# A change to a kernel

A Trainium2 kernel in raw Bass. Each change is traced through the code before it is run; then its result is given, and at the end why.

## The inputs

From the reference program:

~~~python
kernel_name = 'mk_adj_preln_d1_adj_r2_0b76ef'
_drawn_inputs = setup_inputs
def setup_inputs(seed: int=0):
    np.random.seed(seed)
    _w = jnp.asarray
    def _rec_inputs():
        import jax
        import jax.numpy as jnp
        _gk = jax.random.key(seed)
        x = -0.0005207 + 1.001 * jax.random.normal(jax.random.fold_in(_gk, 1), (4096, 128), jnp.float32)
        _w = (1.0 + jnp.arange(4096, dtype=jnp.float32)) ** (-0.5)
        _w = _w / _w.mean()
        _pij = jnp.clip(0.00195312 * _w[:, None] * _w[None, :], 0.0, 1.0)
        _a = jax.random.uniform(jax.random.fold_in(_gk, 2), (4096, 4096)) < _pij
        adj = _a.astype(jnp.int32)
        return (x, adj)
    x, adj = _rec_inputs()
    def _L0_gnn_setup():
        import jax, jax.numpy as jnp
        import numpy as np
        N, IN_DIM, OUT_DIM = (4096, 128, 128)
        NEG_INF = -1000000000.0
        key = jax.random.key(seed)
        k1, k2, k3, k4 = jax.random.split(key, 4)
        X = jax.random.normal(k1, (N, IN_DIM), dtype=jnp.float32)
        A = jax.random.randint(k2, (N, N), 0, 2).astype(jnp.int32)
        W_fc = jax.random.normal(k3, (IN_DIM, OUT_DIM), dtype=jnp.float32) * (1.0 / np.sqrt(IN_DIM))
        b_fc = jnp.zeros((OUT_DIM,), dtype=jnp.float32)
        w_att = jax.random.normal(k4, (2 * OUT_DIM,), dtype=jnp.float32) * (1.0 / np.sqrt(2 * OUT_DIM))
        b_att = jnp.zeros((), dtype=jnp.float32)
        return {'X': X, 'A': A, 'W_fc': W_fc, 'b_fc': b_fc, 'w_att': w_att, 'b_att': b_att}
    _L0_gnn_all = _L0_gnn_setup()
    _L0_gnn_in = {k: v for k, v in _L0_gnn_all.items() if k in ('W_fc', 'b_fc', 'w_att', 'b_att')}
    del _L0_gnn_all
    return {'x': x, 'adj': adj, 'L0_gnn_W_fc': _L0_gnn_in['W_fc'], 'L0_gnn_b_fc': _L0_gnn_in['b_fc'], 'L0_gnn_w_att': _L0_gnn_in['w_att'], 'L0_gnn_b_att': _L0_gnn_in['b_att']}
def setup_inputs(seed=0):
    import zlib
    import numpy as np
    out = dict(_drawn_inputs(seed))
    spreads = {'L0_gnn_b_fc': (0.0, 0.1)}
    factors = {}
    for name, (base, spread) in spreads.items():
        noise = np.random.default_rng([zlib.crc32(name.encode()), seed]).standard_normal(out[name].shape)
        drawn = base * np.exp(spread * noise) if base else spread * noise
        out[name] = jnp.asarray(drawn.astype(out[name].dtype))
    for name, factor in factors.items():
        out[name] = (out[name] * factor).astype(out[name].dtype)
    return out
~~~

## The kernel

This version passes the check below. Lines that stand in the diff are not repeated here, as marked.

~~~python
from contextlib import ExitStack
import concourse.bass as bass
from concourse import mybir
P = 128
ALU = mybir.AluOpType
ACT = mybir.ActivationFunctionType
BF16 = mybir.dt.bfloat16
F32 = mybir.dt.float32
I32 = mybir.dt.int32
AX_X = mybir.AxisListType.X
RMAX = bass.bass_isa.ReduceOp.max
RADD = bass.bass_isa.ReduceOp.add
SUB = 4
NEG_INF = -1.0e9
EPS = 1.0e-5
MAX_SPREAD = 40.0
LOWEST_SCORE = -9.0e8
def gnn_kernel(nc, x, adj_t, adj, w_fc, w_fc_t, b_fc, w_att, a_att, b_att, out):
    N, D = x.shape
# ... lines 20 to 27 stand in the diff
    with ExitStack() as ctx:
        def sb(name, shape, dt):
# ... lines 30 to 37 stand in the diff
        xc = sb("xc", [P, 2, Q, D], F32)
        hT = sb("hT", [P, 2, Q, P], F32)
        rest = sb("rest", [P, 2, Q, D], F32)
        evac = sb("evac", [P, SUB, GC], F32)
        num = sb("num", [P, SUB, D], F32)
        w_ext = sb("w_ext", [P, E], F32)
        w_t = sb("w_t", [P, D], F32)
        a_sb = sb("a_sb", [P, 2], F32)
        b_row = sb("b_row", [P, D], F32)
# ... lines 47 to 59 stand in the diff
        wr = sb("wr", [P, T], F32)
        dmx = sb("dmx", [P, 1], F32)
        dtop = sb("dtop", [1, 1], F32)
        negD = sb("negD", [P, 1], F32)
        den = sb("den", [P, SUB], F32)
        emp = sb("emp", [P, SUB], F32)
        rden = sb("rden", [P, SUB], F32)
        sneg = sb("sneg", [P, 2], F32)
        snegr = sb("snegr", [P, 2], F32)
        a_row = sb("a_row", [P, 2, D], F32)
        ab = sb("ab", [P, 2, D], F32)
        ba = sb("ba", [P, 2], F32)
        batt = sb("batt", [P, 1], F32)
# ... lines 73 to 84 stand in the diff
        gen_den = sb("gen_den", [P, 1], F32)
        gen_rden = sb("gen_rden", [P, 1], F32)
        d_line = nc.dram_tensor("d_line", [P, T], F32)
        bank = ctx.enter_context(nc.psum_tensor("bank", [P, 8, 512], F32))
        ps_T = [bank[:, i, :] for i in range(2)]
        ps_H = [bank[:, 2 + 2 * i:4 + 2 * i, 0:2 * E] for i in range(2)]
        ps_gen = bank[:, 2, 0:D]
        ps_wa = bank[:, 6, 0:2]
        ps_dmx = bank[0:1, 6, 128:256]
        ps_negD = bank[:, 7, 0:1]
        s_w = sem("s_w")
# ... lines 96 to 101 stand in the diff
        s_wext = sem("s_wext")
        s_dve = sem("s_dve")
        s_stats = sem("s_stats")
        s_xc = sem("s_xc")
        s_T = sem("s_T")
# ... lines 107 to 114 stand in the diff
        s_psD = sem("s_psD")
        s_negD = sem("s_negD")
        s_wt = sem("s_wt")
        s_wr = sem("s_wr")
        s_wparts = sem("s_wparts")
        s_g1 = sem("s_g1")
        s_rest = sem("s_rest")
        s_g2 = sem("s_g2")
        s_g3 = sem("s_g3")
        s_mask = sem("s_mask")
        s_chunk = sem("s_chunk")
# ... lines 126 to 132 stand in the diff
        s_out = sem("s_out")
        s_ab = sem("s_ab")
        s_sneg = sem("s_sneg")
        s_snegr = sem("s_snegr")
        s_flag = sem("s_flag")
        g_d = sem("g_d")
        g_dline = sem("g_dline")
        g_dB = sem("g_dB")
        g_row = sem("g_row")
        g_read = sem("g_read")
        g_dve = sem("g_dve")
        g_score = sem("g_score")
        g_prob = sem("g_prob")
        g_T = sem("g_T")
        g_pT = sem("g_pT")
        g_mm = sem("g_mm")
        g_res = sem("g_res")
        g_out = sem("g_out")
        x_v = x.rearrange("(p t) d -> p t d", p=P)
        out_v = out.rearrange("(p t) d -> p t d", p=P)
        adj_v = adj.rearrange("(p t) j -> p t j", p=P)
        block = ctx.enter_context(nc.Block())
        @block.sync
        def _(sp):
            for k in range(XP):
                sp.dma_start(xs[:, k * Q:(k + 1) * Q, :], x_v[:, k * Q:(k + 1) * Q, :]).then_inc(s_x[k], 16)
                if k == 0:
                    sp.dma_start(w_t[:], w_fc_t).then_inc(s_w, 16)
                    sp.dma_start(a_sb[:], a_att).then_inc(s_w, 16)
                    sp.dma_start(w_ext[:, 0:D], w_fc).then_inc(s_w, 16)
            sp.dma_start(b_row[:], b_fc.partition_broadcast(P)).then_inc(s_b, 16)
            sp.dma_start(a_row[:].rearrange("p c d -> p (c d)"), w_att.partition_broadcast(P)).then_inc(s_ab, 16)
# ... lines 165 to 174 stand in the diff
                sp.wait_ge(g_d, 1)
# ... lines 176 to 182 stand in the diff
                    sp.dma_start(gen_x[:], x_v[:, bass.ds(s, 1), :].rearrange("p o d -> p (o d)")).then_inc(g_row, 16)
                    sp.wait_ge(g_res, s + 1)
                    sp.dma_start(out_v[:, bass.ds(s, 1), :].rearrange("p o d -> p (o d)"), gen_x[:]).then_inc(g_out, 16)
                    sp.wait_ge(g_out, s * 16 + 16)
                    sp.sem_inc(g_read, 1)
# ... lines 188 to 216 stand in the diff
                if k < XP:
# ... lines 218 to 225 stand in the diff
                                   ps_H[(k - 1) % 2]).then_inc(s_HS, 1)
# ... lines 227 to 250 stand in the diff
                with act.Fori(0, T) as s:
                    act.wait_ge(g_score, s + 1)
                    nc.scalar.activation(gen_p, gen_s, ACT.Exp, bias=gen_nmax[:],
                                         accum_out=gen_den[:]).then_inc(g_prob, 1)
                    for k in range(XP):
                        act.wait_ge(g_T, s * XP + k + 1)
                        if k >= 2:
                            act.wait_ge(g_mm, s * XP + k - 1)
                        nc.scalar.copy(hT[:, k % 2].rearrange("p q n -> p (q n)"), ps_T[k % 2]).then_inc(g_pT, 1)
            act.end_ifs()
        @block.vector
        def _(dve):
            chain = [0]
            def link(ins):
                chain[0] += 1
                ins.then_inc(s_dve, 1)
                dve.wait_ge(s_dve, chain[0])
            def means(k):
                dve.wait_ge(s_x[k], 16)
# ... lines 270 to 286 stand in the diff
            nc.vector.memset(den[:], 0.0).then_inc(s_comb, 1)
            nc.vector.memset(emp[:], 0.0).then_inc(s_evac, 1)
            dve.wait_ge(s_wa, 1)
            nc.vector.tensor_copy(w_ext[:, D:E], ps_wa).then_inc(s_wext, 1)
            means(0)
# ... lines 292 to 315 stand in the diff
            dve.wait_ge(s_dmxT, 1)
# ... lines 317 to 342 stand in the diff
                last = nc.vector.tensor_tensor(ab[:, i, :], a_row[:, i, :], b_row[:], ALU.mult)
            link(last)
            link(nc.vector.tensor_reduce(ba[:], ab[:], AX_X, ALU.add))
            link(nc.vector.tensor_tensor(s_full[:], HS[:, :, D], rstd[:], ALU.mult))
            link(nc.vector.tensor_scalar(s_full[:], s_full[:], ba[:, 0:1], None, ALU.add))
            nc.vector.tensor_reduce(sneg[:, 0:1], d0[:], AX_X, ALU.min, negate=True)
            nc.vector.tensor_reduce(sneg[:, 1:2], s_full[:], AX_X, ALU.min, negate=True).then_inc(s_sneg, 1)
            dve.wait_ge(s_snegr, 1)
            link(nc.vector.tensor_scalar(low[:, 0:1], snegr[:, 0:1], negD[:], MAX_SPREAD,
                                         ALU.subtract, ALU.is_le))
            link(nc.vector.tensor_tensor(low[:, 1:2], ba[:, 1:2], batt[:], ALU.add))
            link(nc.vector.tensor_scalar(low[:, 1:2], low[:, 1:2], snegr[:, 0:1], snegr[:, 1:2],
                                         ALU.subtract, ALU.subtract))
            link(nc.vector.scalar_tensor_tensor(out=low[:, 0:1], in0=low[:, 1:2], scalar=LOWEST_SCORE,
                                                in1=low[:, 0:1], op0=ALU.is_ge, op1=ALU.mult))
            nc.vector.tensor_scalar(flag[:], low[:, 0:1], 0.0, None, ALU.is_equal).then_inc(s_flag, 1)
            before_loop = chain[0]
            per_group = 5 + SUB
            def combine(g, base):
                def step(i, ins):
                    ins.then_inc(s_dve, 1)
                    dve.wait_ge(s_dve, base + i)
                dve.wait_ge(s_evac, (g + 1) * SUB + 1)
                step(1, nc.vector.tensor_tensor(num[:], evac[:, :, 0:D], evac[:, :, D:2 * D], ALU.add))
                step(2, nc.vector.tensor_tensor(num[:], num[:], evac[:, :, 2 * D:3 * D], ALU.add))
# ... lines 368 to 399 stand in the diff
                                                          scalar=rstd[:, t:t + 1], in1=b_row[:],
                                                          op0=ALU.mult, op1=ALU.add)
                last.then_inc(g_read, 1)
                dve.wait_ge(g_read, 1)
                dve.wait_ge(g_dB, 16)
                with dve.Fori(0, T) as s:
                    dve.wait_ge(g_row, s * 32 + 32)
                    nc.vector.tensor_scalar(gen_s, gen_d, s_full[:, bass.ds(s, 1)], batt[:],
                                            ALU.add, ALU.add).then_inc(g_dve, 1)
                    dve.wait_ge(g_dve, s * 5 + 1)
                    nc.vector.scalar_tensor_tensor(out=gen_p, in0=gen_adj, scalar=0.0, in1=gen_s,
                                                   op0=ALU.is_gt, op1=ALU.mult).then_inc(g_dve, 1)
                    dve.wait_ge(g_dve, s * 5 + 2)
                    nc.vector.tensor_scalar(gen_s, gen_adj, 0.0, 1.0, ALU.is_gt, ALU.subtract).then_inc(g_dve, 1)
                    dve.wait_ge(g_dve, s * 5 + 3)
                    nc.vector.scalar_tensor_tensor(out=gen_s, in0=gen_s, scalar=-NEG_INF, in1=gen_p,
                                                   op0=ALU.mult, op1=ALU.add).then_inc(g_dve, 1)
                    dve.wait_ge(g_dve, s * 5 + 4)
                    nc.vector.tensor_reduce(gen_nmax[:], gen_s, AX_X, ALU.max, negate=True).then_inc(g_score, 1)
                    dve.wait_ge(g_prob, s + 1)
                    nc.vector.reciprocal(gen_rden[:], gen_den[:]).then_inc(g_dve, 1)
                    dve.wait_ge(g_dve, s * 5 + 5)
                    dve.wait_ge(g_mm, s * XP + XP)
                    nc.vector.scalar_tensor_tensor(out=gen_x[:], in0=ps_gen, scalar=gen_rden[:], in1=gen_x[:],
                                                   op0=ALU.mult, op1=ALU.add).then_inc(g_res, 1)
            dve.end_ifs()
        @block.tensor
        def _(pe):
            pe.wait_ge(s_w, 48)
            nc.tensor.matmul(ps_wa, w_t[:], a_sb[:], start=True, stop=True).then_inc(s_wa, 1)
            pe.wait_ge(s_id, 1)
            pe.wait_ge(s_wext, 1)
            for k in range(XP + 1):
                if k < XP:
                    pe.wait_ge(s_xc, k + 1)
                    if k >= 2:
                        pe.wait_ge(s_hT, k - 1)
                    for q in range(Q):
                        last = nc.tensor.transpose(ps_T[k % 2][:, q * P:(q + 1) * P], xc[:, k % 2, q, :], ident[:])
                    last.then_inc(s_T, 1)
                if k >= 1:
                    j = k - 1
                    pe.wait_ge(s_hT, j + 1)
                    if j >= 2:
                        pe.wait_ge(s_HS, j - 1)
                    for q in range(Q):
                        last = nc.tensor.matmul(ps_H[j % 2][:, q // 2, (q % 2) * E:(q % 2 + 1) * E],
                                                hT[:, j % 2, q, :], w_ext[:], start=True, stop=True)
                    last.then_inc(s_H, 1)
            pe.wait_ge(s_dmx, 1)
            nc.tensor.transpose(ps_dmx, dmx[:], ident[:]).then_inc(s_dmxT, 1)
# ... lines 451 to 471 stand in the diff
                with pe.Fori(0, T) as s:
                    pe.wait_ge(g_prob, s + 1)
                    pe.wait_ge(g_read, s + 1)
                    prob = gen_p.rearrange("m (p t) -> m t p", t=T)
                    for k in range(XP + 1):
                        if k < XP:
                            pe.wait_ge(g_pT, s * XP + k - 1) if k >= 2 else None
                            for q in range(Q):
                                last = nc.tensor.transpose(ps_T[k % 2][:, q * P:(q + 1) * P],
                                                           prob[:, k * Q + q, :], ident[:])
                            last.then_inc(g_T, 1)
                        if k >= 1:
                            j = k - 1
                            pe.wait_ge(g_pT, s * XP + j + 1)
                            for q in range(Q):
                                last = nc.tensor.matmul(ps_gen, hT[:, j % 2, q, :], gen_H[:, j * Q + q, :],
                                                        start=(j == 0 and q == 0), stop=(j == XP - 1 and q == Q - 1))
                            last.then_inc(g_mm, 1)
            pe.end_ifs()
def kernel(x, adj, L0_gnn_W_fc, L0_gnn_b_fc, L0_gnn_w_att, L0_gnn_b_att):
    import numpy as np
    import concourse.bacc as bacc
    from concourse.bass_utils import run_bass_kernel_spmd
    x, adj = np.asarray(x), np.asarray(adj)
    w, b = np.asarray(L0_gnn_W_fc), np.asarray(L0_gnn_b_fc)
    a, b_att = np.asarray(L0_gnn_w_att), np.asarray(L0_gnn_b_att)
    n, d = x.shape
# ... lines 499 to 506 stand in the diff
    }
    nc = bacc.Bacc("TRN2", target_bir_lowering=False, num_devices=1)
    ins = [nc.dram_tensor(k, v.shape, mybir.dt.from_np(v.dtype), kind="ExternalInput").ap() for k, v in arrays.items()]
    out = nc.dram_tensor("out", x.shape, mybir.dt.from_np(x.dtype), kind="ExternalOutput").ap()
    gnn_kernel(nc, *ins, out)
    return run_bass_kernel_spmd(nc, [arrays], core_ids=[0]).results[0]["out"]
~~~

## The check

Each version is built for the chip and then run in the instruction-level simulator with its race detector on. The run must end, and the outputs must be finite and agree with the reference within bounds. A version can fail by a data race, a semaphore race, a deadlock, NaN or inf, wrong values, a read of memory that it has not written, or a refusal by the build. The simulator fills memory that was never written with NaN and refuses most reads of bytes that still belong to an earlier tile.

## Change 1, to the kernel above

~~~diff
--- before.py
+++ after.py
@@ -20,8 +20,8 @@
     T = N // P
     GROUPS, CHUNKS = adj_t.shape[0], adj_t.shape[1]
     Q = T // CHUNKS
-    GW = SUB * P
     XP = T // Q
+    UNITS = [(0, 1), (1, 2), (2, 4)] + [(t, t + Q) for t in range(Q, T, Q)]
     E = D + 2
     GC = 3 * D + 3
     assert D == P and GROUPS * SUB == T and XP == CHUNKS
@@ -30,8 +30,8 @@
             return ctx.enter_context(nc.sbuf_tensor(name, shape, dt))
         def sem(name):
             return ctx.enter_context(nc.semaphore(name))
-        adj_int = sb("adj_int", [P, CHUNKS, Q, GW], I32)
-        mask = sb("mask", [P, CHUNKS, Q, GW], BF16)
+        adj_int = sb("adj_int", [P, CHUNKS, SUB, Q * P], I32)
+        mask = sb("mask", [P, CHUNKS, SUB, Q * P], BF16)
         G = sb("G", [P, T, GC + 1], BF16)
         xs = sb("xs", [P, T, D], F32)
         HS = sb("HS", [P, T, E], F32)
@@ -47,13 +47,16 @@
         ident = sb("ident", [P, P], F32)
         neg1 = sb("neg1", [1, P], F32)
         sumH = sb("sumH", [P, D], F32)
-        partH = sb("partH", [P, D], F32)
+        part = sb("part", [P, Q, D], F32)
+        prod = sb("prod", [P, Q, D], F32)
         stats = sb("stats", [P, T, 6], F32)
-        sum2 = sb("sum2", [P, T], F32)
+        mean = sb("mean", [P, T], F32)
         dm = sb("dm", [P, T], F32)
         var = sb("var", [P, T], F32)
         rstd = sb("rstd", [P, T], F32)
-        expo = sb("expo", [P, T], F32)
+        nhalf = sb("nhalf", [P, T], F32)
+        rsq = sb("rsq", [P, T], F32)
+        seed = sb("seed", [P, T], I32)
         d0 = sb("d0", [P, T], F32)
         wt = sb("wt", [P, T], F32)
         wrest = sb("wrest", [P, T], F32)
@@ -73,12 +76,12 @@
         s_full = sb("s_full", [P, T], F32)
         low = sb("low", [P, 2], F32)
         flag = sb("flag", [P, 1], I32)
-        wide = adj_int[:].rearrange("p c q n -> p (c q n)").rearrange("p (b j) -> p b j", b=4)
+        wide = adj_int[:].rearrange("p c s n -> p (c s n)").rearrange("p (b j) -> p b j", b=4)
         gen_adj = wide[:, 0, :]
         gen_d = wide[:, 1, :].bitcast(F32)
         gen_s = wide[:, 2, :].bitcast(F32)
         gen_p = wide[:, 3, :].bitcast(F32)
-        gen_H = mask[:].rearrange("p c q n -> p (c q n)").bitcast(F32)[:, 0:T * D].rearrange("p (t d) -> p t d", t=T)
+        gen_H = mask[:].rearrange("p c s n -> p (c s n)").bitcast(F32)[:, 0:T * D].rearrange("p (t d) -> p t d", t=T)
         d_full = sb("d_full", [P, T], F32)
         gen_x = sb("gen_x", [P, D], F32)
         gen_nmax = sb("gen_nmax", [P, 1], F32)
@@ -96,6 +99,7 @@
         s_b = sem("s_b")
         s_x = [sem(f"s_x{k}") for k in range(XP)]
         s_adj = [sem(f"s_adj{c}") for c in range(CHUNKS)]
+        s_last = [sem(f"s_last{s}") for s in range(SUB)]
         s_id0 = sem("s_id0")
         s_id = sem("s_id")
         s_wa = sem("s_wa")
@@ -107,8 +111,6 @@
         s_hT = sem("s_hT")
         s_H = sem("s_H")
         s_HS = sem("s_HS")
-        s_var = sem("s_var")
-        s_rstd = sem("s_rstd")
         s_dmx = sem("s_dmx")
         s_dmxT = sem("s_dmxT")
         s_dtop = sem("s_dtop")
@@ -126,7 +128,7 @@
         s_evac = sem("s_evac")
         s_comb = sem("s_comb")
         s_res = sem("s_res")
-        s_partH = sem("s_partH")
+        s_mean = sem("s_mean")
         s_sumH = sem("s_sumH")
         s_pool = sem("s_pool")
         s_xb = sem("s_xb")
@@ -165,10 +167,16 @@
             sp.dma_start(batt[:], b_att.partition_broadcast(P)).then_inc(s_ab, 16)
             for c in range(CHUNKS):
                 sp.dma_start(adj_int[:, c], adj_t[0, c]).then_inc(s_adj[c], 16)
-            with sp.Fori(1, GROUPS) as g:
+            with sp.Fori(1, GROUPS - 1) as g:
                 for c in range(CHUNKS):
                     sp.wait_ge(s_mask, (g - 1) * CHUNKS + c + 1)
-                    sp.dma_start(adj_int[:, c], adj_t[bass.ds(g, 1), c].rearrange("o p q n -> (o p) q n")).then_inc(s_adj[c], 16)
+                    sp.dma_start(adj_int[:, c], adj_t[bass.ds(g, 1), c].rearrange("o p s n -> (o p) s n")).then_inc(s_adj[c], 16)
+            for c in range(CHUNKS):
+                sp.wait_ge(s_mask, (GROUPS - 2) * CHUNKS + c + 1)
+                if c < CHUNKS - 1:
+                    sp.dma_start(adj_int[:, c], adj_t[GROUPS - 1, c]).then_inc(s_adj[c], 16)
+            for s in range(SUB):
+                sp.dma_start(adj_int[:, CHUNKS - 1, s], adj_t[GROUPS - 1, CHUNKS - 1][:, s]).then_inc(s_last[s], 16)
             sp.wait_ge(s_flag, 1)
             general = sp.value_load(flag[0:1, 0:1], min_val=0, max_val=1)
             with sp.If(general != 0):
@@ -176,7 +184,7 @@
                 sp.dma_start(d_line.ap(), d_full[:]).then_inc(g_dline, 16)
                 sp.wait_ge(g_dline, 16)
                 sp.dma_start(gen_d, d_line.ap().rearrange("p t -> (p t)").partition_broadcast(P)).then_inc(g_dB, 16)
-                sp.wait_ge(s_out, 16 * GROUPS)
+                sp.wait_ge(s_out, 16 * (GROUPS - 1 + SUB))
                 with sp.Fori(0, T) as s:
                     sp.wait_ge(g_read, s + 1)
                     sp.dma_start(gen_adj, adj_v[:, bass.ds(s, 1), :].rearrange("p o j -> p (o j)")).then_inc(g_row, 16)
@@ -188,29 +196,60 @@
             sp.end_ifs()
         @block.gpsimd
         def _(pool):
-            nc.gpsimd.memset(expo[:], -0.5)
             nc.gpsimd.memset(neg1[:], -1.0)
             nc.gpsimd.memset(ident[:], 0.0).then_inc(s_id0, 1)
             pool.wait_ge(s_id0, 1)
             nc.gpsimd.affine_select(out=ident[:], in_=ident[:], compare_op=ALU.not_equal, fill=1.0, base=0,
                                     pattern=[[-1, P]], channel_multiplier=1).then_inc(s_id, 1)
-            pool.wait_ge(s_var, 1)
-            nc.gpsimd.tensor_tensor(rstd[:], var[:], expo[:], ALU.pow).then_inc(s_rstd, 1)
-            for k in range(XP):
-                pool.wait_ge(s_g2, k + 1)
-                nc.gpsimd.tensor_tensor(G[:, k * Q:(k + 1) * Q, 2 * D:3 * D], rest[:, k % 2],
-                                        G[:, k * Q:(k + 1) * Q, D:2 * D], ALU.subtract).then_inc(s_g3, 1)
-            pool.wait_ge(s_partH, 1)
-            nc.gpsimd.partition_all_reduce(sumH[:], partH[:], P, RADD).then_inc(s_sumH, 1)
+            for k in range(XP - 1):
+                pool.wait_ge(s_mean, k + 1)
+                if k >= 2:
+                    pool.wait_ge(s_T, k - 1)
+                nc.gpsimd.tensor_tensor(xc[:, k % 2], xs[:, k * Q:(k + 1) * Q, :],
+                                        mean[:, k * Q:(k + 1) * Q].unsqueeze(2).to_broadcast([P, Q, D]),
+                                        ALU.subtract).then_inc(s_xc, 1)
+            pool.wait_ge(s_wt, 1)
+            nc.gpsimd.tensor_copy(G[:, :, 3 * D], wt[:]).then_inc(s_pool, 1)
+            pool.wait_ge(s_pool, 1)
+            nc.gpsimd.tensor_tensor(wrest[:], wt[:], G[:, :, 3 * D], ALU.subtract).then_inc(s_pool, 1)
+            pool.wait_ge(s_pool, 2)
+            nc.gpsimd.tensor_copy(G[:, :, 3 * D + 1], wrest[:]).then_inc(s_pool, 1)
+            pool.wait_ge(s_pool, 3)
+            nc.gpsimd.tensor_tensor(G[:, :, 3 * D + 2], wrest[:], G[:, :, 3 * D + 1],
+                                    ALU.subtract).then_inc(s_wparts, 1)
+            for u, (t0, t1) in enumerate(UNITS):
+                pool.wait_ge(s_g2, u + 1)
+                nc.gpsimd.tensor_tensor(G[:, t0:t1, 2 * D:3 * D], rest[:, u % 2, 0:t1 - t0],
+                                        G[:, t0:t1, D:2 * D], ALU.subtract).then_inc(s_g3, 1)
             pool.wait_ge(s_sneg, 1)
             nc.gpsimd.partition_all_reduce(snegr[:], sneg[:], P, RMAX).then_inc(s_snegr, 1)
+            step = 3
+            pool.wait_ge(s_g3, len(UNITS))
+            for k in range(XP):
+                dst = part if k == 0 else prod
+                nc.gpsimd.tensor_tensor(dst[:], HS[:, k * Q:(k + 1) * Q, 0:D],
+                                        rstd[:, k * Q:(k + 1) * Q].unsqueeze(2).to_broadcast([P, Q, D]),
+                                        ALU.mult).then_inc(s_pool, 1)
+                step += 1
+                pool.wait_ge(s_pool, step)
+                if k > 0:
+                    nc.gpsimd.tensor_tensor(part[:], part[:], prod[:], ALU.add).then_inc(s_pool, 1)
+                    step += 1
+                    pool.wait_ge(s_pool, step)
+            half = Q // 2
+            while half >= 1:
+                nc.gpsimd.tensor_tensor(part[:, 0:half], part[:, 0:half], part[:, half:2 * half],
+                                        ALU.add).then_inc(s_pool, 1)
+                step += 1
+                pool.wait_ge(s_pool, step)
+                half //= 2
+            nc.gpsimd.partition_all_reduce(sumH[:], part[:, 0, :], P, RADD).then_inc(s_sumH, 1)
             pool.wait_ge(s_b, 16)
             pool.wait_ge(s_xc, XP)
-            for k in range(XP):
-                last = nc.gpsimd.tensor_tensor(
-                    xs[:, k * Q:(k + 1) * Q, :], xs[:, k * Q:(k + 1) * Q, :],
-                    b_row[:].unsqueeze(1).to_broadcast([P, Q, D]), ALU.add)
-            last.then_inc(s_xb, 1)
+            for g in range(GROUPS):
+                rows = xs[:, g * SUB:(g + 1) * SUB, :]
+                nc.gpsimd.tensor_tensor(rows, rows, b_row[:].unsqueeze(1).to_broadcast([P, SUB, D]),
+                                        ALU.add).then_inc(s_xb, 1)
         @block.scalar
         def _(act):
             for k in range(XP + 1):
@@ -218,8 +257,7 @@
                     act.wait_ge(s_T, k + 1)
                     if k >= 2:
                         act.wait_ge(s_H, k - 1)
-                    nc.scalar.activation(hT[:, k % 2].rearrange("p q n -> p (q n)"), ps_T[k % 2], ACT.Relu,
-                                         scale=0.5).then_inc(s_hT, 1)
+                    nc.scalar.activation(hT[:, k % 2].rearrange("p q n -> p (q n)"), ps_T[k % 2], ACT.Relu).then_inc(s_hT, 1)
                 if k >= 1:
                     act.wait_ge(s_H, k)
                     nc.scalar.copy(HS[:, (k - 1) * Q:k * Q, :].rearrange("p (b u) e -> p b (u e)", b=2),
@@ -227,24 +265,36 @@
             act.wait_ge(s_negD, 1)
             nc.scalar.activation(wt[:], d0[:], ACT.Exp, bias=negD[:]).then_inc(s_wt, 1)
             act.wait_ge(s_wr, 1)
-            for k in range(XP + 1):
-                if k < XP:
-                    for t in range(k * Q, (k + 1) * Q):
+            for u in range(len(UNITS) + 1):
+                if u < len(UNITS):
+                    for t in range(*UNITS[u]):
                         last = nc.scalar.activation(G[:, t, 0:D], HS[:, t, 0:D], ACT.Copy, scale=wr[:, t:t + 1])
                     last.then_inc(s_g1, 1)
-                if k >= 1:
-                    act.wait_ge(s_rest, k)
-                    nc.scalar.copy(G[:, (k - 1) * Q:k * Q, D:2 * D], rest[:, (k - 1) % 2]).then_inc(s_g2, 1)
-            with act.Fori(0, GROUPS // 2) as pair:
+                if u >= 1:
+                    t0, t1 = UNITS[u - 1]
+                    act.wait_ge(s_rest, u)
+                    nc.scalar.copy(G[:, t0:t1, D:2 * D], rest[:, (u - 1) % 2, 0:t1 - t0]).then_inc(s_g2, 1)
+            def empty_banks(g, half, products_done):
+                act.wait_ge(s_chunk, products_done)
+                act.wait_ge(s_comb, g + 1)
+                for s in range(SUB):
+                    nc.scalar.copy(evac[:, s, :], bank[:, half * SUB + s, 0:GC]).then_inc(s_evac, 1)
+                act.wait_ge(s_res, g + 1)
+                rows = bass.ds(g * SUB, SUB)
+                act.dma_start(out_v[:, rows, :], xs[:, rows, :]).then_inc(s_out, 16)
+            with act.Fori(0, GROUPS // 2 - 1) as pair:
                 for half in range(2):
-                    act.wait_ge(s_chunk, pair * (2 * CHUNKS) + (half + 1) * CHUNKS)
-                    act.wait_ge(s_comb, pair * 2 + half + 1)
-                    for s in range(SUB):
-                        nc.scalar.copy(evac[:, s, :], bank[:, half * SUB + s, 0:GC]).then_inc(s_evac, 1)
-                    act.wait_ge(s_res, pair * 2 + half + 1)
-                    rows = bass.ds((pair * 2 + half) * SUB, SUB)
-                    act.dma_start(out_v[:, rows, :], xs[:, rows, :]).then_inc(s_out, 16)
-            act.wait_ge(s_out, 16 * GROUPS)
+                    empty_banks(pair * 2 + half, half, (pair * 2 + half + 1) * CHUNKS)
+            empty_banks(GROUPS - 2, 0, (GROUPS - 1) * CHUNKS)
+            act.wait_ge(s_comb, GROUPS)
+            for s in range(SUB):
+                act.wait_ge(s_chunk, GROUPS * CHUNKS - 1 + s + 1)
+                nc.scalar.copy(evac[:, s, :], bank[:, SUB + s, 0:GC]).then_inc(s_evac, 1)
+            for s in range(SUB):
+                act.wait_ge(s_res, GROUPS - 1 + s + 1)
+                row = (GROUPS - 1) * SUB + s
+                act.dma_start(out_v[:, row, :], xs[:, row, :]).then_inc(s_out, 16)
+            act.wait_ge(s_out, 16 * (GROUPS - 1 + SUB))
             act.wait_ge(s_flag, 1)
             general = act.value_load(flag[0:1, 0:1], min_val=0, max_val=1)
             with act.If(general != 0):
@@ -270,17 +320,17 @@
                 for t in range(k * Q, (k + 1) * Q):
                     last = nc.vector.bn_stats(stats[:, t, :], xs[:, t, :])
                 last.then_inc(s_stats, 1)
-            def masks(n, g, c):
+            def masks(g, c):
                 dve.wait_ge(s_adj[c], (g + 1) * 16)
-                return nc.vector.tensor_scalar(mask[:, c].rearrange("p q n -> p (q n)"),
-                                               adj_int[:, c].rearrange("p q n -> p (q n)"), 0.0, None, ALU.is_gt)
-            def rest_of(k):
-                dve.wait_ge(s_g1, k + 1)
-                if k >= 2:
-                    dve.wait_ge(s_g3, k - 1)
-                for q in range(Q):
-                    t = k * Q + q
-                    last = nc.vector.scalar_tensor_tensor(out=rest[:, k % 2, q, :], in0=HS[:, t, 0:D],
+                return nc.vector.tensor_scalar(mask[:, c].rearrange("p s n -> p (s n)"),
+                                               adj_int[:, c].rearrange("p s n -> p (s n)"), 0.0, None, ALU.is_gt)
+            def rest_of(u):
+                dve.wait_ge(s_g1, u + 1)
+                if u >= 2:
+                    dve.wait_ge(s_g3, u - 1)
+                t0, t1 = UNITS[u]
+                for t in range(t0, t1):
+                    last = nc.vector.scalar_tensor_tensor(out=rest[:, u % 2, t - t0, :], in0=HS[:, t, 0:D],
                                                           scalar=wr[:, t:t + 1], in1=G[:, t, 0:D],
                                                           op0=ALU.mult, op1=ALU.subtract)
                 last.then_inc(s_rest, 1)
@@ -292,24 +342,33 @@
             for k in range(XP):
                 if k + 1 < XP:
                     means(k + 1)
+                tiles = slice(k * Q, (k + 1) * Q)
                 dve.wait_ge(s_stats, k + 1)
-                link(nc.vector.tensor_tensor(sum2[:, k * Q:(k + 1) * Q], stats[:, k * Q:(k + 1) * Q, 1],
-                                             stats[:, k * Q:(k + 1) * Q, 4], ALU.add))
-                if k >= 2:
-                    dve.wait_ge(s_T, k - 1)
-                for q in range(Q):
-                    t = k * Q + q
-                    last = nc.vector.tensor_scalar(xc[:, k % 2, q, :], xs[:, t, :], 2.0, sum2[:, t:t + 1],
-                                                   ALU.mult, ALU.subtract)
-                last.then_inc(s_xc, 1)
-            link(nc.vector.tensor_tensor(dm[:], stats[:, :, 1], stats[:, :, 4], ALU.subtract))
+                link(nc.vector.tensor_tensor(dm[:, tiles], stats[:, tiles, 4], stats[:, tiles, 1], ALU.subtract))
+                nc.vector.scalar_tensor_tensor(out=mean[:, tiles], in0=dm[:, tiles], scalar=0.5,
+                                               in1=stats[:, tiles, 1], op0=ALU.mult, op1=ALU.add).then_inc(s_mean, 1)
+            dve.wait_ge(s_mean, XP)
+            dve.wait_ge(s_T, XP - 2)
+            for q in range(Q):
+                t = (XP - 1) * Q + q
+                last = nc.vector.tensor_scalar(xc[:, (XP - 1) % 2, q, :], xs[:, t, :], mean[:, t:t + 1], None,
+                                               ALU.subtract)
+            last.then_inc(s_xc, 1)
             link(nc.vector.tensor_tensor(var[:], stats[:, :, 2], stats[:, :, 5], ALU.add))
             link(nc.vector.scalar_tensor_tensor(out=dm[:], in0=dm[:], scalar=0.25, in1=dm[:],
                                                 op0=ALU.mult, op1=ALU.mult))
             link(nc.vector.tensor_scalar(var[:], var[:], 1.0 / D, EPS, ALU.mult, ALU.add))
-            nc.vector.tensor_tensor(var[:], var[:], dm[:], ALU.add).then_inc(s_var, 1)
-            masks(0, 0, 0).then_inc(s_mask, 1)
-            dve.wait_ge(s_rstd, 1)
+            link(nc.vector.tensor_tensor(var[:], var[:], dm[:], ALU.add))
+            link(nc.vector.tensor_scalar(seed[:], var[:].bitcast(I32), 1, None, ALU.logical_shift_right))
+            link(nc.vector.tensor_scalar(rstd[:].bitcast(I32), seed[:], -1.0, float(0x5F3759DF),
+                                         ALU.mult, ALU.add))
+            link(nc.vector.tensor_scalar(nhalf[:], var[:], -0.5, None, ALU.mult))
+            for _ in range(3):
+                link(nc.vector.tensor_tensor(rsq[:], rstd[:], rstd[:], ALU.mult))
+                link(nc.vector.tensor_tensor(rsq[:], rsq[:], nhalf[:], ALU.mult))
+                link(nc.vector.scalar_tensor_tensor(out=rstd[:], in0=rsq[:], scalar=1.5, in1=rstd[:],
+                                                    op0=ALU.add, op1=ALU.mult))
+            masks(0, 0).then_inc(s_mask, 1)
             dve.wait_ge(s_HS, XP)
             link(nc.vector.tensor_tensor(d0[:], HS[:, :, D + 1], rstd[:], ALU.mult))
             nc.vector.reduce_max(dmx[:], d0[:], AX_X).then_inc(s_dmx, 1)
@@ -317,26 +376,15 @@
             nc.vector.reduce_max(dtop[:], ps_dmx, AX_X).then_inc(s_dtop, 1)
             dve.wait_ge(s_psD, 1)
             nc.vector.tensor_copy(negD[:], ps_negD).then_inc(s_negD, 1)
-            masks(1, 0, 1).then_inc(s_mask, 1)
+            masks(0, 1).then_inc(s_mask, 1)
             dve.wait_ge(s_wt, 1)
             nc.vector.tensor_tensor(wr[:], wt[:], rstd[:], ALU.mult).then_inc(s_wr, 1)
-            link(nc.vector.tensor_copy(G[:, :, 3 * D], wt[:]))
-            link(nc.vector.tensor_tensor(wrest[:], wt[:], G[:, :, 3 * D], ALU.subtract))
-            link(nc.vector.tensor_copy(G[:, :, 3 * D + 1], wrest[:]))
-            nc.vector.tensor_tensor(G[:, :, 3 * D + 2], wrest[:], G[:, :, 3 * D + 1],
-                                    ALU.subtract).then_inc(s_wparts, 1)
             dve.wait_ge(s_wr, 1)
-            for k in range(XP):
-                rest_of(k)
-                if k + 2 < CHUNKS:
-                    masks(k + 2, 0, k + 2).then_inc(s_mask, 1)
-            link(nc.vector.tensor_scalar(partH[:], HS[:, 0, 0:D], rstd[:, 0:1], None, ALU.mult))
-            for t in range(1, T):
-                ins = nc.vector.scalar_tensor_tensor(out=partH[:], in0=HS[:, t, 0:D], scalar=rstd[:, t:t + 1],
-                                                     in1=partH[:], op0=ALU.mult, op1=ALU.add)
-                if t < T - 1:
-                    link(ins)
-            ins.then_inc(s_partH, 1)
+            for u in range(len(UNITS)):
+                rest_of(u)
+                c = u - len(UNITS) + CHUNKS
+                if c >= 2:
+                    masks(0, c).then_inc(s_mask, 1)
             dve.wait_ge(s_ab, 32)
             dve.wait_ge(s_b, 16)
             for i in range(2):
@@ -368,32 +416,65 @@
                 nc.vector.tensor_reduce(den[:], evac[:, :, 3 * D:3 * D + 3], AX_X, ALU.add).then_inc(s_comb, 1)
                 dve.wait_ge(s_comb, g + 2)
                 step(3, nc.vector.tensor_scalar(emp[:], den[:], 0.0, None, ALU.is_equal))
-                step(4, nc.vector.scalar_tensor_tensor(out=den[:], in0=emp[:], scalar=float(N), in1=den[:],
-                                                       op0=ALU.mult, op1=ALU.add))
+                step(4, nc.vector.tensor_tensor(den[:], emp[:], den[:], ALU.add))
                 step(5, nc.vector.reciprocal(rden[:], den[:]))
+                dve.wait_ge(s_xb, g + 1)
                 for s in range(SUB):
-                    ins = nc.vector.scalar_tensor_tensor(out=num[:, s, :], in0=sumH[:], scalar=emp[:, s:s + 1],
-                                                         in1=num[:, s, :], op0=ALU.mult, op1=ALU.add)
+                    row = xs[:, bass.ds(g * SUB + s, 1), :].rearrange("p o d -> p (o d)")
+                    ins = nc.vector.scalar_tensor_tensor(out=row, in0=num[:, s, :], scalar=rden[:, s:s + 1],
+                                                         in1=row, op0=ALU.mult, op1=ALU.add)
                     ins.then_inc(s_dve, 1)
                 dve.wait_ge(s_dve, base + 5 + SUB)
                 for s in range(SUB):
                     row = xs[:, bass.ds(g * SUB + s, 1), :].rearrange("p o d -> p (o d)")
-                    ins = nc.vector.scalar_tensor_tensor(out=row, in0=num[:, s, :], scalar=rden[:, s:s + 1],
+                    ins = nc.vector.scalar_tensor_tensor(out=row, in0=sumH[:], scalar=emp[:, s:s + 1],
                                                          in1=row, op0=ALU.mult, op1=ALU.add)
                 ins.then_inc(s_res, 1)
+            def combine_bank(s, base):
+                def step(i, ins):
+                    ins.then_inc(s_dve, 1)
+                dve.wait_ge(s_evac, (GROUPS - 1) * SUB + s + 2)
+                row = xs[:, (GROUPS - 1) * SUB + s, :]
+                col = slice(s, s + 1)
+                step(1, nc.vector.tensor_reduce(den[:, col], evac[:, s, 3 * D:3 * D + 3], AX_X, ALU.add))
+                step(2, nc.vector.tensor_tensor(num[:, s, :], evac[:, s, 0:D], evac[:, s, D:2 * D], ALU.add))
+                dve.wait_ge(s_dve, base + 1)
+                step(3, nc.vector.tensor_scalar(emp[:, col], den[:, col], 0.0, None, ALU.is_equal))
+                dve.wait_ge(s_dve, base + 2)
+                step(4, nc.vector.tensor_tensor(num[:, s, :], num[:, s, :], evac[:, s, 2 * D:3 * D], ALU.add))
+                dve.wait_ge(s_dve, base + 3)
+                step(5, nc.vector.tensor_tensor(den[:, col], emp[:, col], den[:, col], ALU.add))
+                step(6, nc.vector.scalar_tensor_tensor(out=row, in0=sumH[:], scalar=emp[:, col], in1=row,
+                                                       op0=ALU.mult, op1=ALU.add))
+                dve.wait_ge(s_dve, base + 5)
+                step(7, nc.vector.reciprocal(rden[:, col], den[:, col]))
+                dve.wait_ge(s_dve, base + 7)
+                nc.vector.scalar_tensor_tensor(out=row, in0=num[:, s, :], scalar=rden[:, col], in1=row,
+                                               op0=ALU.mult, op1=ALU.add).then_inc(s_res, 1)
             dve.wait_ge(s_sumH, 1)
-            dve.wait_ge(s_xb, 1)
-            with dve.Fori(1, GROUPS) as g:
+            nc.vector.tensor_scalar(sumH[:], sumH[:], 1.0 / N, None, ALU.mult).then_inc(s_dve, 1)
+            dve.wait_ge(s_dve, before_loop + 1)
+            before_loop += 1
+            with dve.Fori(1, GROUPS - 1) as g:
                 for c in range(CHUNKS):
                     dve.wait_ge(s_chunk, (g - 1) * CHUNKS + c + 1)
-                    masks(None, g, c).then_inc(s_mask, 1)
+                    masks(g, c).then_inc(s_mask, 1)
                     if c == CHUNKS - 2:
                         combine(g - 1, before_loop + (g - 1) * per_group)
-            combine(GROUPS - 1, before_loop + (GROUPS - 1) * per_group)
+            for c in range(CHUNKS - 1):
+                dve.wait_ge(s_chunk, (GROUPS - 2) * CHUNKS + c + 1)
+                masks(GROUPS - 1, c).then_inc(s_mask, 1)
+            combine(GROUPS - 2, before_loop + (GROUPS - 2) * per_group)
+            for s in range(SUB):
+                dve.wait_ge(s_last[s], 16)
+                nc.vector.tensor_scalar(mask[:, CHUNKS - 1, s], adj_int[:, CHUNKS - 1, s], 0.0, None,
+                                        ALU.is_gt).then_inc(s_mask, 1)
+            for s in range(SUB):
+                combine_bank(s, before_loop + (GROUPS - 1) * per_group + s * 7)
             dve.wait_ge(s_flag, 1)
             general = dve.value_load(flag[0:1, 0:1], min_val=0, max_val=1)
             with dve.If(general != 0):
-                dve.wait_ge(s_res, GROUPS)
+                dve.wait_ge(s_res, GROUPS - 1 + SUB)
                 nc.vector.tensor_scalar(d_full[:], d0[:], ba[:, 1:2], None, ALU.add).then_inc(g_d, 1)
                 for t in range(T):
                     last = nc.vector.scalar_tensor_tensor(out=gen_H[:, t, :], in0=HS[:, t, 0:D],
@@ -451,21 +532,35 @@
             pe.wait_ge(s_dtop, 1)
             nc.tensor.matmul(ps_negD, neg1[:], dtop[:], start=True, stop=True).then_inc(s_psD, 1)
             pe.wait_ge(s_wparts, 1)
-            with pe.Fori(0, GROUPS // 2) as pair:
-                for half in range(2):
-                    for c in range(CHUNKS):
-                        pe.wait_ge(s_g3, c + 1)
-                        pe.wait_ge(s_mask, pair * (2 * CHUNKS) + half * CHUNKS + c + 1)
-                        if c == 0 and half:
-                            pe.wait_ge(s_evac, pair * (2 * SUB) + 1)
-                        for q in range(Q):
-                            for s in range(SUB):
-                                last = nc.tensor.matmul(
-                                    bank[:, half * SUB + s, 0:GC], mask[:, c, q, s * P:(s + 1) * P],
-                                    G[:, c * Q + q, 0:GC],
-                                    start=(c == 0 and q == 0), stop=(c == CHUNKS - 1 and q == Q - 1))
-                        last.then_inc(s_chunk, 1)
+            def products(g, half, c):
+                pe.wait_ge(s_mask, g * CHUNKS + c + 1)
+                for q in range(Q):
+                    t = c * Q + q
+                    if t in [t0 for t0, _ in UNITS]:
+                        pe.wait_ge(s_g3, [t0 for t0, _ in UNITS].index(t) + 1)
+                    for s in range(SUB):
+                        last = nc.tensor.matmul(bank[:, half * SUB + s, 0:GC], mask[:, c, s, q * P:(q + 1) * P],
+                                                G[:, t, 0:GC], start=(t == 0), stop=(t == T - 1))
+                last.then_inc(s_chunk, 1)
+            with pe.Fori(0, GROUPS // 2 - 1) as pair:
+                for c in range(CHUNKS):
+                    products(pair * 2, 0, c)
+                pe.wait_ge(s_evac, pair * (2 * SUB) + 1)
+                for c in range(CHUNKS):
+                    products(pair * 2 + 1, 1, c)
                 pe.wait_ge(s_evac, pair * (2 * SUB) + SUB + 1)
+            for c in range(CHUNKS):
+                products(GROUPS - 2, 0, c)
+            pe.wait_ge(s_evac, (GROUPS - 2) * SUB + 1)
+            for c in range(CHUNKS - 1):
+                products(GROUPS - 1, 1, c)
+            for s in range(SUB):
+                pe.wait_ge(s_mask, GROUPS * CHUNKS - 1 + s + 1)
+                for q in range(Q):
+                    t = (CHUNKS - 1) * Q + q
+                    last = nc.tensor.matmul(bank[:, SUB + s, 0:GC], mask[:, CHUNKS - 1, s, q * P:(q + 1) * P],
+                                            G[:, t, 0:GC], start=False, stop=(t == T - 1))
+                last.then_inc(s_chunk, 1)
             pe.wait_ge(s_flag, 1)
             general = pe.value_load(flag[0:1, 0:1], min_val=0, max_val=1)
             with pe.If(general != 0):
@@ -499,8 +594,8 @@
     tiles = n // P
     chunks = 8
     adj_t = np.ascontiguousarray(
-        adj.reshape(P, tiles // SUB, SUB, P, chunks, tiles // chunks).transpose(1, 4, 3, 5, 2, 0)
-    ).reshape(tiles // SUB, chunks, P, tiles // chunks, SUB * P)
+        adj.reshape(P, tiles // SUB, SUB, P, chunks, tiles // chunks).transpose(1, 4, 3, 2, 5, 0)
+    ).reshape(tiles // SUB, chunks, P, SUB, tiles // chunks * P)
     arrays = {
         "x": x, "adj_t": adj_t, "adj": adj, "w_fc": w, "w_fc_t": np.ascontiguousarray(w.T), "b_fc": b,
         "w_att": a, "a_att": np.ascontiguousarray(a.reshape(2, d).T), "b_att": b_att.reshape(1),
~~~

### Trace

1. The hunks in order, with N=4096, P=128, T=32, CHUNKS=XP=GROUPS=8, Q=SUB=4, E=130, GC=387.
 - Constants: `GW` goes and `UNITS` arrives: (0,1),(1,2),(2,4),(4,8)…(28,32), 10 entries.
 - `adj_int` and `mask` become [P,8,4,512].
 - New `part`, `prod`, `mean`, `nhalf`, `rsq`, `seed`; `partH`, `sum2`, `expo` go.
 - Semaphores `s_last`, `s_mean` are added; `s_var`, `s_rstd`, `s_partH` go.
 - SP: the last group's loads are peeled and its chunk 7 is split over `s_last`.
 - Pool takes centring for chunks 0..6, the weight parts, the sum of H, and a per-group `s_xb`.
 - ACT: Relu loses its scale, G is built by unit, the last group is emptied bank by bank.
 - DVE: `mean`, the chunk 7 centring, a Newton rsqrt, a new `combine`, and `combine_bank`.
 - PE: `products` and the peeled last group. Host: new transpose order.

2. Layout. The host transpose (1,4,3,2,5,0) gives [group, chunk, P, SUB, Q, P], reshaped to SUB and Q*P. The matmul reads `mask[:, c, s, q * P:(q + 1) * P]`, which matches. `adj_t[GROUPS - 1, CHUNKS - 1][:, s]` is [P,512], as is `adj_int[:, CHUNKS - 1, s]`. Byte counts of the two large tensors do not change. New buffers add roughly 4 KiB against about 190 KB in total, clear of the 208 KiB the Trainium skill gives as usable SBUF.

3. Mask counts. Unit u yields mask c = u-10+8 when c>=2, so u=4..9 gives c=2..7, following masks 0 and 1: eight for group 0. Groups 1..6 bring 56, group 7's first seven chunks bring 63, and the four pieces 64..67. PE's final wait is `GROUPS * CHUNKS - 1 + s + 1` = 64+s. SP reloads chunk c of group 7 after `s_mask` 48+c+1, which is group 6's mask of chunk c. These agree.

4. `s_chunk` and bank use. Groups 0..6 give 56, then 63, then 64..67; ACT waits 64+s. Is `mask[:, 7, s]` rewritten while group 6 still multiplies? DVE itself waits only to 55, but `combine(GROUPS - 2, ...)` waits `s_evac` 29, and ACT makes those copies after `s_chunk` 56. That closes it. PE waits `s_evac` 25 before group 7, so group 5's banks are empty.

5. Arithmetic. `mean` = 0.5*(m2-m1)+m1, and xc = x-mean without the factor 2, so dropping `scale=0.5` is consistent. The seed is a shifted bit pattern subtracted from 0x5F3759DF. The Trainium skill puts DVE arithmetic in fp32, exact only below 2^24, so the seed is rounded by some tens of units, which three Newton steps absorb. Empty rows get den=1 and sumH/N, as the mean requires. Values look right.

6. Centring. Pool runs k=0..6 with `...ALU.subtract).then_inc(s_xc, 1)` after `s_mean` k+1 and, for k>=2, `s_T` k-1. DVE runs k=7 with `last.then_inc(s_xc, 1)` after `dve.wait_ge(s_mean, XP)` and `dve.wait_ge(s_T, XP - 2)`. The semaphore that one engine used to raise now has two writers. Does anything put DVE's increment after Pool's seventh?

7. By hand at the end. `s_T`=6 means chunks 0..5 are transposed, so PE had `s_xc`>=6: Pool's increments for chunks 0..5. Pool's chunk 6 needs `s_mean` 7 and `s_T` 5, and may still be running when `s_T` reaches 6. DVE then may finish chunk 7, into `xc[:, 1]`, and raise `s_xc` from 6 to 7. PE for chunk 6 executes `pe.wait_ge(s_xc, k + 1)` = 7. Either Pool's chunk 6 or DVE's chunk 7 can meet it. In the second case PE transposes `xc[:, 0]` while Pool still writes it.

8. Can an indirect edge save it? DVE's waits before that increment are on `s_x`, `s_stats`, `s_dve`, `s_mean` and `s_T` 6; none carries Pool's chunk 6 completion. An edge would need `s_T` 7, which is PE's own later transpose. The Trainium skill's architecture page says engines run independently and synchronise only through semaphores. So the two increments are unordered and the wait at 7 is ambiguous. Pool, with one instruction of 512 elements per partition already under way, will often finish first, but nothing requires it.

9. Pool's other new work. The weight parts are chained by `s_pool` 1..3 and end in `s_wparts`, which PE awaits. The unit subtraction waits `s_g2` u+1, and `rest` reuse waits `s_g3` u-1. The HS sum chains on `step`, starting at 3: the multiply is 4, then 5, 6 and so on, each awaited before the next read. No fault here.

10. `s_xb` is now raised once per group. `combine` has `dve.wait_ge(s_xb, g + 1)`, whose largest call is g=6, so 7. `combine_bank` reads and writes rows 28..31 of `xs` with waits only on `s_evac` and `s_dve`. Pool writes those rows for g=7 and raises `s_xb` to 8. Does any wait ask for 8? None in the printed lines: `s_sumH` comes before these adds. Pool's final add and `combine_bank`'s step 6 on the same bytes are therefore unordered. This is a second fault, a data race, much later in the run.

11. `combine_bank` otherwise. It uses seven `s_dve` steps per bank with base offset `s * 7`; den, emp, rden and num each have a wait between write and read. `s_evac` 7*4+s+2 = 30+s is the count after bank s. ACT copied after `s_res` 7, so reuse of `emp` and `num` follows group 6's last reads. `s_res` ends at 11 and `s_out` at 16*11, matching both waits.

12. Weighing. Two orderings are missing. The earlier is `s_xc`, with unordered increments from Pool and DVE and a PE wait at 7 that either can satisfy; the ambiguity exists on every schedule, as the structure of the waits shows. The later is the missing wait for `s_xb` 8 before rows 28..31, a data race. The detector should reach the centring stage first, so a semaphore race is the forecast, with a data race the nearest alternative.

Verdict before the run: it fails with a semaphore race (chance of passing: 4 in 100).

### Result

The version failed with a semaphore race.

~~~text
SemaphoreRace: DVE (I-636) increments semaphore 128:s_xc from 7 to 8 and is not ordered after PE (I-1175)'s wait for it >= 7, which can be met by Pool (I-241) (incremented it to 7) and also by this update: on hardware the wait may pass after either.
~~~

## Trying a fix

Step 7 found this: DVE (I-636) raises `s_xc` from 7 to 8 unordered with Pool (I-241)'s seventh increment, so PE (I-1175)'s wait for 7 is ambiguous. DVE must wait for seven first. Step 10's missing `s_xb` wait in `combine_bank` is mended too.

~~~diff
--- before.py
+++ after.py
@@ -350,4 +350,5 @@
             dve.wait_ge(s_mean, XP)
             dve.wait_ge(s_T, XP - 2)
+            dve.wait_ge(s_xc, XP - 1)
             for q in range(Q):
                 t = (XP - 1) * Q + q
@@ -435,4 +436,5 @@
                     ins.then_inc(s_dve, 1)
                 dve.wait_ge(s_evac, (GROUPS - 1) * SUB + s + 2)
+                dve.wait_ge(s_xb, GROUPS)
                 row = xs[:, (GROUPS - 1) * SUB + s, :]
                 col = slice(s, s + 1)
~~~

DVE's increment now follows all seven from Pool, hence every increment that PE's wait counts. Pool's seven need only `s_mean` and `s_T` up to 5, so no cycle arises. The wait for `s_xb` 8 orders Pool's last bias add before rows 28 to 31 are touched, and Pool needs nothing from group 7. No count or allocation changes. The remaining risk is a hidden fault in the staggered `s_dve` waits of `combine_bank` or in the integer seed. Chance of passing: 84 in 100.

The patched version passed the check.

The run confirms that the two waits together satisfy the check; neither was tested alone, so `s_xb` as a second fault is not proven by a run, and nothing was run on a chip. The `s_xc` wait cures the reported race. It stands before all four centring instructions, though only the increment needs it, and gives up their overlap with Pool's chunk 6. The `s_xb` wait likewise precedes five steps that leave `xs` alone.

## Why change 1 failed

The rule that decides the case: an increment outside a wait's count that could help meet it must be ordered after that wait, or after the increments that the wait counted. DVE's increment for chunk 7 was ordered after neither. In the kernel before the change DVE alone raised `s_xc`, in chunk order, and that protected these lines.

A chip could be harmed, since engines run in parallel and only semaphores order them. If DVE's increment came first, PE could transpose `xc[:, 0]` while Pool still wrote it (not run).

The trace in hindsight. Steps 6 and 7 decided it and hold, as does step 8's conclusion that the two increments are unordered. Step 8's statement that "An edge would need `s_T` 7" is false: DVE's own wait for `s_xc` 7, which the patch adds, makes the edge without it. Step 8's list of DVE's waits leaves out `dve.wait_ge(s_wa, 1)`, which carries nothing from Pool's chunk 6. The order in step 7, with DVE making 7, is the other case the message allows (not run). Step 10's second fault follows from the printed lines, but no message showed it, and the patched version mended it in the same try. Step 8's remark that Pool often finishes first was a guess about timing and carried no weight.

To carry over. When a change moves some of a loop's increments to another engine but keeps one semaphore, check for each wait value whether an increment of the other engine that the wait does not count can arrive early enough to help meet it.
